# A change to a kernel

A Trainium2 kernel in Tile. Each change is traced through the code before it is run; then its result is given, and at the end why.

## The inputs

The reference program's inputs, by name, type and shape:

~~~text
x: float32 [4, 1024, 512]
ctx_1024: float32 [4, 1024, 512]
L0_xattn_Wq: float32 [512, 512]
L0_xattn_Wk: float32 [512, 512]
L0_xattn_Wv: float32 [512, 512]
L0_xattn_bv: float32 [512]
L0_xattn_Wo: float32 [512, 512]
L0_xattn_bo: float32 [512]
L0_ffn_controller: float32 [512, 32, 4]
L0_ffn_f1: float32 [512, 32, 4, 32]
L0_ffn_bias: float32 [32, 4, 32]
L0_ffn_f2: float32 [32, 4, 32, 512]
~~~

## The kernel

This version passes the check below. Lines that stand in the diff are not repeated here, as marked.

~~~python
import math
from collections import deque
from contextlib import ExitStack
import concourse.bass as bass
import concourse.tile as tile
from concourse import mybir
from concourse.bass import ds, ts
from concourse.masks import make_identity
from concourse._compat import with_exitstack
F32 = mybir.dt.float32
BF16 = mybir.dt.bfloat16
AF = mybir.ActivationFunctionType
ALU = mybir.AluOpType
AX = mybir.AxisListType
PSUM = bass.MemoryType.PSUM
P = 128
EPS = 1e-5
NEG = -3.0e38
def layernorm_stats(nc, pool, x, n, eps_exp):
    stats = pool.tile([P, n, 6], F32, tag="ln_stats", name="ln_stats")
    mv = pool.tile([P, n, 2], F32, tag="ln_mv", name="ln_mv")
    rstd = pool.tile([P, n], F32, tag="ln_rstd", name="ln_rstd")
    for i in range(n):
        nc.vector.bn_stats(stats[:, i, :], x[:, i, :])
        nc.vector.bn_aggr(mv[:, i, :], stats[:, i, :])
    nc.vector.tensor_scalar_add(rstd, mv[:, :, 1], EPS)
# ... lines 27 to 36 stand in the diff
    R = P // HD
    HS = 512
    scale = 1.0 / math.sqrt(HD)
    NU = B * NC
    LARGE, SMALL, TURN = 0.86, 0.11, 0.2
    now, dve, act, bank = [0.0], [0.0], [0.0], [0.0]
    read = deque([0.0] * 3)
    def given(engine, cost):
        engine[0] = max(engine[0], now[0] + 0.2) + cost
        return engine[0]
    def scores_free():
        return max(read[0], read[1]) + 0.1
    def scores_given(work, engine, cost):
        now[0] = max(now[0], scores_free()) + work
        for _ in range(2):
            read.popleft()
            read.append(given(engine, cost))
    wpool = ctx.enter_context(tc.tile_pool(name="attn_w", bufs=1))
    cpool = ctx.enter_context(tc.tile_pool(name="attn_ctx", bufs=3))
    kvpool = ctx.enter_context(tc.tile_pool(name="attn_kv", bufs=3))
    qpool = ctx.enter_context(tc.tile_pool(name="attn_q", bufs=2))
    ppool = ctx.enter_context(tc.tile_pool(name="attn_p", bufs=6))
    apool = ctx.enter_context(tc.tile_pool(name="attn_acc", bufs=4))
    spool = ctx.enter_context(tc.tile_pool(name="attn_small", bufs=2))
    opool = ctx.enter_context(tc.tile_pool(name="attn_out", bufs=2))
    ps_s = ctx.enter_context(tc.tile_pool(name="ps_s", bufs=3, space=PSUM))
    ps_av = ctx.enter_context(tc.tile_pool(name="ps_av", bufs=1, space=PSUM))
    ps_m = ctx.enter_context(tc.tile_pool(name="ps_m", bufs=1, space=PSUM))
    weights = {}
    def load_weight(key, src):
        w = wpool.tile([P, NC, D], F32, tag=f"w_{key}", name=f"w_{key}")
        nc.sync.dma_start(w, src.rearrange("(c p) n -> p c n", p=P))
        weights[key] = w
    cts, xnTs = {}, {}
    def load_ctx(b, half):
        ct = cpool.tile([P, NC, HS], F32, tag="ct", name=f"ct_{b}_{half}")
        nc.sync.dma_start(ct, ctxT[b, :, ts(half, HS)].rearrange("(c p) t -> p c t", p=P))
        cts[b, half] = ct
    def load_step(b, half):
        load_ctx(b, half)
        return
        yield
    x_t = x.rearrange("b (h t p) d -> b h p t d", p=P, t=4)
    def ln_steps(b):
        held, ready = {}, {}
        def load(half):
            if half == 0:
                xnTs[b] = qpool.tile([P, NC, S], F32, tag="xnT", name=f"xnT_{b}", bufs=1)
            xt = qpool.tile([P, 4, D], F32, tag="xt", name=f"xt_{b}_{half}", bufs=1)
            nc.sync.dma_start(xt, x_t[b, half])
            held[half] = xt
        def center(t):
            half, i = divmod(t, 4)
# ... lines 90 to 98 stand in the diff
            if t % 4 < 3:
                center(t + 1)
            xn = ready.pop(t)
            px = ps_m.tile([P, NC, P], F32, tag="pm", name=f"px_{b}_{t}")
            for c in range(NC):
                nc.tensor.transpose(px[:, c, :], xn[:, ts(c, P)], ident)
            yield 4 * SMALL, act, 0.6
            nc.scalar.copy(xnTs[b][:, :, ts(t, P)], px)
        return load, center, step
    ks, vs, qs = {}, {}, {}
    def kq_steps(u):
        b, hc = divmod(u, NC)
        def k_step(half):
            if half == 0:
                ks[u] = kvpool.tile([P, S], F32, tag="kT", name=f"kT_{u}")
            pk = ps_m.tile([P, HS], F32, tag="pm", name=f"pk_{u}_{half}")
            for c in range(NC):
                nc.tensor.matmul(
                    pk, lhsT=weights["k"][:, c, ts(hc, P)], rhs=cts[b, half][:, c, :],
                    start=(c == 0), stop=(c == NC - 1),
                )
                yield (LARGE,) if c < NC - 1 else (LARGE, act, 0.6)
            nc.scalar.copy(ks[u][:, ts(half, HS)], pk)
        def q_step(half):
            if half == 0:
                qs[u] = kvpool.tile([P, S], F32, tag="qT", name=f"qT_{u}")
            pq = ps_m.tile([P, HS], F32, tag="pm", name=f"pq_{u}_{half}")
            for c in range(NC):
                nc.tensor.matmul(
                    pq, lhsT=weights["q"][:, c, ts(hc, P)], rhs=xnTs[b][:, c, ts(half, HS)],
                    start=(c == 0), stop=(c == NC - 1),
                )
                yield (LARGE,) if c < NC - 1 else (LARGE, act, 0.6)
            nc.scalar.activation(qs[u][:, ts(half, HS)], pq, AF.Copy, scale=scale)
        return [q_step(0), q_step(1)], [k_step(0), k_step(1)]
    def v_steps(u):
        b, hc = divmod(u, NC)
        def v_step(half):
            if half == 0:
                vs[u] = kvpool.tile([P, NT, P], F32, tag="v", name=f"v_{u}", bufs=2)
            pv = ps_m.tile([P, 4, P], F32, tag="pm", name=f"pv_{u}_{half}")
            for t in range(4):
                for c in range(NC):
                    nc.tensor.matmul(
                        pv[:, t, :], lhsT=cts[b, half][:, c, ts(t, P)],
                        rhs=weights["v"][:, c, ts(hc, P)],
                        start=(c == 0), stop=(c == NC - 1),
                    )
                yield (LARGE,) if t < 3 else (LARGE, dve, 0.7)
            nc.vector.tensor_tensor(
                vs[u][:, ts(half, 4), :], pv,
                bv_sb[:, ts(hc, P)].unsqueeze(1).to_broadcast([P, 4, P]), ALU.add,
# ... lines 151 to 169 stand in the diff
            )
# ... lines 171 to 177 stand in the diff
        nc.gpsimd.memset(m, 0.0)
        nc.gpsimd.affine_select(
            out=m, in_=m, compare_op=ALU.is_ge, fill=NEG, base=base,
            pattern=[[-(P + 2), P]], channel_multiplier=P + 1,
        )
        masks.append(m)
# ... lines 184 to 198 stand in the diff
        nc.vector.memset(m, 0.0)
        mxs_tiles.append(m)
    nms, mxTs = {}, {}
    pieces = [(i, c0, min(HS, (i + 1) * P - c0)) for i in range(NT) for c0 in range(0, (i + 1) * P, HS)]
    def score_piece(u, k):
        i, c0, n = pieces[k]
        kT, qT = ks[u], qs[u]
        half = i // 4
        if (u, half) not in nms:
            nms[u, half] = spool.tile([P, 2, 4, R], F32, tag=f"nm{half}", name=f"nm_{u}_{half}")
        nm = nms[u, half]
        scs = [
            ps_s.tile([P, 2, HS], F32, tag="sc", name=f"sc_{u}_{k}_{g}") for g in range(2)
        ]
        diag = c0 + n == (i + 1) * P
        for r in range(R):
            rr = ds(r * HD, HD)
            nc.tensor.matmul(
                scs[r // 2][:, r % 2, :n], lhsT=qT[rr, ts(i, P)], rhs=kT[rr, ds(c0, n)],
                start=True, stop=not diag,
            )
        if diag:
            for r in range(R):
                nc.tensor.matmul(
                    scs[r // 2][:, r % 2, ds(n - P, P)], lhsT=ident16,
                    rhs=masks[0 if i == 0 else 1], start=False, stop=True,
                )
        scores_given(LARGE * n / HS + (0.45 if diag else 0.1), dve, 0.15 + 2.1e-3 * n)
        for g in range(2):
            nc.vector.tensor_reduce(
                nm[:, c0 // HS, i % 4, ts(g, 2)], scs[g][:, :, :n], AX.X, ALU.max, negate=True
            )
    def split_maxima(u, half):
        nm = nms.pop((u, half))
        if half == 1:
            nc.vector.tensor_tensor(nm[:, 0], nm[:, 0], nm[:, 1], ALU.min)
        mxs = mxs_tiles[half]
        n = nm[:, 0]
        nc.vector.tensor_copy(mxs[:, :, :, 0], n)
        rest = spool.tile([P, 4, R], F32, tag="rest", name=f"rest_{u}_{half}")
        nc.vector.tensor_tensor(rest, n, mxs[:, :, :, 0], ALU.subtract)
        nc.vector.tensor_copy(mxs[:, :, :, 1], rest)
        nc.vector.tensor_tensor(rest, rest, mxs[:, :, :, 1], ALU.subtract)
        nc.vector.tensor_copy(mxs[:, :, :, 2], rest)
        given(dve, 1.0)
        yield None
        pt = ps_m.tile([P, 4, P], BF16, tag="pm", name=f"pmx_{u}_{half}")
        for i in range(4):
            nc.tensor.transpose(pt[:, i, :], mxs[:, i].rearrange("p r m -> p (r m)"), ident16)
        yield 0.3, dve, 0.4
        mxT = spool.tile([P, HS], BF16, tag=f"mxT{half}", name=f"mxT_{u}_{half}", bufs=1 + half)
        nc.vector.tensor_copy(mxT, pt.rearrange("p i q -> p (i q)"))
        mxTs[u, half] = mxT
    blocks = [(h, j) for h in range(2) for j in range(4 * (h + 1))]
    prs, accs, avs = {}, {}, {}
    def first_query(h, j):
        return max(0, j - 4 * h) * P
    def key_block(u, k):
        h, j = blocks[k]
        kT, qT, mxT = ks[u], qs[u], mxTs[u, h]
        q0 = first_query(h, j)
        n = HS - q0
        scs = [
            ps_s.tile([P, 2, HS], F32, tag="sc", name=f"st_{u}_{k}_{g}") for g in range(2)
        ]
        for r in range(R):
            rr = ds(r * HD, HD)
            nc.tensor.matmul(
                scs[r // 2][:, r % 2, :n], lhsT=kT[rr, ts(j, P)],
                rhs=qT[rr, ds(h * HS + q0, n)], start=True, stop=False,
            )
        for r in range(R):
            rr = ds(r * HD, HD)
            nc.tensor.matmul(
                scs[r // 2][:, r % 2, :n], lhsT=ones16[rr, :], rhs=mxT[rr, ds(q0, n)],
                start=False, stop=True,
            )
        scores_given(1.07 * n / HS + 0.22, act, 0.2 + 1.8e-3 * n)
        prs[u, k] = []
        for g in range(2):
            pr = ppool.tile([P, 2, HS], F32, tag="pr", name=f"pr_{u}_{k}_{g}")
            nc.scalar.activation(pr[:, :, :n], scs[g][:, :, :n], AF.Exp)
            if j >= 4 * h:
                d = pr[:, :, :P]
                nc.gpsimd.affine_select(
                    out=d, in_=d, compare_op=ALU.is_ge, fill=0.0, base=0 if j == 0 else -1,
                    pattern=[[0, 2], [P + 1, P]], channel_multiplier=-(P + 2),
                )
            prs[u, k].append(pr)
    def add_sums(u, k, g, engine):
        h, j = blocks[k]
        q0 = first_query(h, j)
        n = HS - q0
        pr = prs[u, k][g]
        if j == 1:
            acc = apool.tile([P, 2, HS], F32, tag="acc", name=f"acc_{u}_{h}_{g}")
            accs[u, h, g] = acc
            before = prs[u, k - 1][g]
            if q0:
                engine.tensor_copy(acc[:, :, :q0], before[:, :, :q0])
            engine.tensor_tensor(acc[:, :, q0:], before[:, :, q0:], pr[:, :, :n], ALU.add)
        elif j > 1:
            acc = accs[u, h, g][:, :, q0:]
            engine.tensor_tensor(acc, acc, pr[:, :, :n], ALU.add)
        if engine is nc.vector and j:
            given(dve, 0.1 + 2.2e-3 * n)
    def weigh_values(u, k):
        h, j = blocks[k]
        q0 = first_query(h, j)
        last = 4 * (h + 1) - 1
        if j == 0:
            avs[u, h] = ps_av.tile([P, HS], F32, tag="av", name=f"av_{u}_{h}")
        pr = prs[u, k]
        for r in range(R):
            rr = ds(r * HD, HD)
            nc.tensor.matmul(
                avs[u, h][rr, q0:], lhsT=vs[u][:, j, rr], rhs=pr[r // 2][:, r % 2, : HS - q0],
                start=(j == 0), stop=(j == last),
            )
        now[0] += LARGE * (HS - q0) / HS + 0.14
        if j == last:
            given(act, 0.6)
            raw = opool.tile([P, HS], F32, tag="raw", name=f"raw_{u}_{h}", bufs=1)
            nc.scalar.copy(raw, avs.pop((u, h)))
# ... lines 323 to 328 stand in the diff
            for r in range(R):
                nc.tensor.matmul(
                    pd[ds(r * HD, HD), :], lhsT=pick[:, g, :],
                    rhs=accs[u, h, r // 2][:, r % 2, ts(g, P)],
                    start=(g == 0), stop=(g == 3),
                )
        yield 0.9, dve, 1.0
        rd = spool.tile([P, P], F32, tag="rd", name=f"rd_{u}_{h}")
        nc.vector.reciprocal(rd, pd)
# ... lines 338 to 347 stand in the diff
    fill, soon = deque(), deque()
    open_step, owed = [None], [0.0]
    def run(step):
        for part in step:
            if part:
                now[0] += part[0]
    def advance(step):
        part = next(step, None)
        if part is None:
            return False
        now[0] += part[0]
        owed[0] -= part[0]
        if len(part) == 1:
            return True
        bank[0] = given(part[1], part[2])
        more = next(step, "end")
        if more is None:
            soon.append((now[0] + 1.5, step))
        return False
    def choose(force):
        for i in range(len(soon)):
            if soon[i][0] <= now[0] or (force and not fill):
                step = soon[i][1]
                del soon[i]
                return step
        return fill.popleft() if fill else None
    def slot(credit, until=0.0):
        owed[0] += credit
        if owed[0] > 0 or now[0] < until:
            now[0] += TURN
        while owed[0] > 0 or now[0] < until:
            if open_step[0] is None:
                if now[0] < bank[0]:
                    return
                open_step[0] = choose(False)
                if open_step[0] is None:
                    return
            if not advance(open_step[0]):
                open_step[0] = None
    def one_part():
        if open_step[0] is None:
            open_step[0] = choose(True)
        if not advance(open_step[0]):
            open_step[0] = None
    def begin(step, wait):
        next(step)
        soon.append((now[0] + wait, step))
    load_weight("q", wqT)
    ln_load, ln_center, ln_step = ln_steps(0)
    ln_load(0)
    ln_center(0)
    load_ctx(0, 0)
    load_weight("k", wkT)
    for t in range(4):
        run(ln_step(t))
    ln_load(1)
    ln_center(4)
    load_ctx(0, 1)
    load_weight("v", wvT)
    bv_sb = wpool.tile([P, D], F32, tag="bv", name="bv_sb")
    nc.sync.dma_start(bv_sb, bv.partition_broadcast(P))
# ... lines 409 to 421 stand in the diff
    next_ln = None
    for u in range(-1, NU):
        b, hc = divmod(u, NC)
# ... lines 425 to 436 stand in the diff
            next_ln[0](0)
            next_ln[1](0)
            norm = [next_ln[2](t) for t in range(4)]
            load_ctx(b + 1, 0)
        elif more and hc == 2:
            next_ln[0](1)
            next_ln[1](4)
# ... lines 444 to 453 stand in the diff
                score_piece(u + 1, k)
                if k == 4:
                    begin(split_maxima(u + 1, 0), 3.0)
                if k == STEPS - 1:
                    begin(split_maxima(u + 1, 1), 3.0)
            weighed = False
            slot(total / (2 * STEPS), scores_free() if u >= 0 else 0.0)
            if u >= 0 and len(pending) == LAG and now[0] < scores_free():
                pending.popleft()()
                weighed = True
            if u >= 0:
                h, j = blocks[k]
                while (u, h) not in mxTs:
                    one_part()
                key_block(u, k)
            if sums:
                sums.popleft()()
            if len(pending) == LAG and not weighed:
                pending.popleft()()
            if u >= 0:
                def add(u=u, k=k):
                    add_sums(u, k, 0, nc.vector)
                def weigh(u=u, k=k):
                    weigh_values(u, k)
                    h, j = blocks[k]
                    if j == 4 * (h + 1) - 1:
                        soon.append((now[0], normalize(u, h)))
                add_sums(u, k, 1, nc.gpsimd)
                sums.append(add)
                pending.append(weigh)
            slot(total / (2 * STEPS), scores_free() if u + 1 < NU else 0.0)
        while fill or open_step[0]:
            one_part()
    while sums:
        sums.popleft()()
    while pending:
# ... lines 490 to 499 stand in the diff
    ES, F, T = 128, 32, 32
    G = N // T
    NT = N // P
# ... lines 503 to 589 stand in the diff
                dst = disp_v[:, r, :, ts(tb, 4)]
                src = pds[r].rearrange("p t e -> p e t")
                if r % 2 == 0:
                    nc.vector.tensor_copy(dst, src)
                else:
                    nc.scalar.copy(dst, src)
        def products(c, disp, f1k, pi, k):
            for q in range(QB):
                nq = k * QB + q
                for j in range(4):
                    nc.tensor.matmul(
                        pi[ts(j, F), q, :],
                        lhsT=f1k[:, ds((q * 4 + j) * F, F)],
                        rhs=disp[:, 16 * (nq // 4) + 4 * j + nq % 4, :],
                        start=(c == 0 and q == 0), stop=(c == NC - 1),
                        skip_group_check=True,
                    )
        def add_bias(half, pi, k):
            for q in range(QB):
                nq = k * QB + q
                nc.scalar.activation(
                    inner[:, nq, ts(half, GH)], pi[:, q, :], AF.Relu, bias=bias_sb[:, nq : nq + 1],
                )
        stages = [(half, c) for half in range(2) for c in range(NC)]
        before, pis = None, None
        order = {mybir.EngineType.PE, mybir.EngineType.DVE, mybir.EngineType.Activation}
        with tc.manual_schedule(engines=order):
# ... lines 617 to 622 stand in the diff
                        for k in range(4)
# ... lines 624 to 641 stand in the diff
        out_v = out.rearrange("(a t p) d -> a p t d", p=P, t=4)
        def evict(on_vector, dst, src):
            if on_vector:
                nc.vector.tensor_copy(dst, src)
            else:
                nc.scalar.copy(dst, src)
        def second_layer(dq, m, y):
            f2t = f2pool.tile([P, 4, DW], F32, tag="f2", name=f"f2_{dq}_{m}")
            nc.sync.dma_start(f2t, f2[dq, m])
            pys = [ps_y.tile([G, 4, DW], F32, tag="py", name=f"py_{dq}_{m}_{j}") for j in range(4)]
            for i in range(4):
                for j in range(4):
                    nc.tensor.matmul(
                        pys[j][:, i, :], lhsT=inner[ts(j, F), 4 * m + i, :],
                        rhs=f2t[ts(j, F), i, :], start=True, stop=True,
                    )
            for j in range(4):
                evict(
                    j == 0 or (j == 2 and dq == 0), y[:, :, ds(16 * m + 4 * j, 4)],
                    pys[j].rearrange("g i d -> g d i"),
                )
        def turn(dq, k, y, yT):
            pt = ps_y.tile([ES, 4, G], F32, tag="py", name=f"pt_{dq}_{k}")
            for i in range(4):
                nc.tensor.transpose(pt[:, i, :], y[:, 4 * k + i, :], ident)
            evict(k % 2 == 0, yT[:, :, ts(k, 4)], pt.rearrange("e i g -> e g i"))
        def combine(dq, a, yT):
            xt = xpool.tile([P, 4, DW], F32, tag="xr", name=f"xr_{dq}_{a}")
            nc.sync.dma_start(xt, x2_v[a, :, :, ts(dq, DW)])
            po = ps_o.tile([P, 4, DW], F32, tag="po", name=f"po2_{dq}_{a}")
            for i in range(4):
# ... lines 673 to 679 stand in the diff
            nc.gpsimd.dma_start(out_v[a, :, :, ts(dq, DW)], xt)
        yT = None
        order = {mybir.EngineType.PE, mybir.EngineType.DVE, mybir.EngineType.Activation}
        with tc.manual_schedule(engines=order):
            for dq in range(DQ + 1):
                before = yT
                if dq < DQ:
                    y = ypool.tile([G, DW, ES], F32, tag="y", name=f"y_{dq}")
                for m in range(NM):
                    if dq < DQ:
                        second_layer(dq, m, y)
                    if dq:
                        combine(dq - 1, m, before)
                if dq < DQ:
                    yT = ypool.tile([ES, G, DW], F32, tag="yT", name=f"yT_{dq}")
                    for k in range(DW // 4):
                        turn(dq, k, y, yT)
@with_exitstack
def xattn_ffn(ctx: ExitStack, tc, x, ctxT, wqT, wkT, wvT, bv, woT, bo, ctrl, f1, biasT, f2, tie, out):
    nc = tc.nc
    B, S, D = x.shape
    N = B * S
    cpool = ctx.enter_context(tc.tile_pool(name="consts", bufs=1))
    dram = ctx.enter_context(tc.tile_pool(name="scratch", bufs=1, space=bass.MemoryType.DRAM))
    ident = cpool.tile([P, P], F32, tag="ident", name="ident")
    make_identity(nc, ident)
    ident16 = cpool.tile([P, P], BF16, tag="ident16", name="ident16")
    nc.vector.tensor_copy(ident16, ident)
    mhalf = cpool.tile([P, 4], F32, tag="mhalf", name="mhalf")
# ... lines 709 to 717 stand in the diff
    from concourse.bass_utils import run_bass_kernel_spmd
    a = {k.replace("L0_", ""): np.asarray(v) for k, v in inputs.items()}
    B, S, D = a["x"].shape
    tie = np.arange(32, dtype=np.float32) * (np.float32(1e-6) / np.float32(31))
    arrays = {
        "x": a["x"],
        "ctxT": a["ctx_1024"].transpose(0, 2, 1),
        "wqT": a["xattn_Wq"].T,
        "wkT": a["xattn_Wk"].T,
        "wvT": a["xattn_Wv"].T,
        "bv": a["xattn_bv"],
        "woT": a["xattn_Wo"].T,
        "bo": a["xattn_bo"],
        "ctrl": a["ffn_controller"].reshape(D, 8, 4, 4).transpose(0, 1, 3, 2).reshape(D, 128),
        "f1": a["ffn_f1"].reshape(D, 4096),
        "biasT": a["ffn_bias"].reshape(32, 128).T,
        "f2": a["ffn_f2"].reshape(8, 4, 128, 4, 128).transpose(3, 0, 2, 1, 4),
        "tie": np.broadcast_to(tie, (128, 32)),
    }
    arrays = {f"in_{k}_dram": np.ascontiguousarray(v) for k, v in arrays.items()}
    nc = bacc.Bacc("TRN2", target_bir_lowering=False, num_devices=1)
    args = [
        nc.dram_tensor(k, v.shape, mybir.dt.from_np(v.dtype), kind="ExternalInput").ap()
        for k, v in arrays.items()
    ]
    out = nc.dram_tensor("out_dram", (B * S, D), F32, kind="ExternalOutput").ap()
    with tile.TileContext(nc) as tc:
        xattn_ffn(tc, *args, out)
    r = run_bass_kernel_spmd(nc, [arrays], core_ids=[0])
    return r.results[0]["out_dram"].reshape(B, S, D)
~~~

## The check

Each version is built for the chip and then run in the instruction-level simulator with its race detector on. The run must end, and the outputs must be finite and agree with the reference within bounds. A version can fail by a data race, a semaphore race, a deadlock, NaN or inf, wrong values, a read of memory that it has not written, or a refusal by the build. The simulator fills memory that was never written with NaN and refuses most reads of bytes that still belong to an earlier tile. Tile gives a tile its slot at its first write; tiles of one tag take their slots in the order in which the code first writes them, while other ready work may be reordered; a deadlock over slots is found when the kernel is built.

## Change 1, to the kernel above

~~~diff
--- before.py
+++ after.py
@@ -27,10 +27,13 @@
     nc.gpsimd.tensor_tensor(rstd, rstd, eps_exp[:, :n], ALU.pow)
     return mv, rstd
 @with_exitstack
-def attention_phase(ctx: ExitStack, tc, consts, x, ctxT, wqT, wkT, wvT, bv, woT, bo, x2_dram):
+def attention_phase(
+    ctx: ExitStack, tc, consts, x, ctxT, wqT, wkT, wvT, bv, woT, bo, ctrl, tie, x2_dram, routed
+):
     nc = tc.nc
     ident, ident16, mhalf = consts
     B, D, S = ctxT.shape
+    ES, T = 128, 32
     HD = 32
     NC = D // P
     NT = S // P
@@ -90,9 +93,9 @@
             if i == 0:
                 held[half] = (held[half], *layernorm_stats(nc, spool, held[half], 4, mhalf))
             xt, mv, rstd = held[half]
-            xn = qpool.tile([P, D], F32, tag="xn", name=f"xn_{b}_{t}")
+            xn = xt[:, i, :]
             nc.vector.tensor_scalar(
-                xn, xt[:, i, :], mv[:, i, 0:1], rstd[:, i : i + 1], ALU.subtract, ALU.mult
+                xn, xn, mv[:, i, 0:1], rstd[:, i : i + 1], ALU.subtract, ALU.mult
             )
             ready[t] = xn
         def step(t):
@@ -151,19 +154,33 @@
             )
         return [v_step(0), v_step(1)]
     atTs = {}
-    residuals = {}
+    residuals, rows, turned, chosen = {}, {}, {}, {}
+    tail = [False]
+    def single(name):
+        if tail[0]:
+            return ps_s.tile([P, 2, HS], F32, tag="sc", name=name)[:, 0, :]
+        return ps_m.tile([P, HS], F32, tag="pm", name=name)
     def load_residual(b, t):
         xt = opool.tile([P, D], F32, tag="xr", name=f"xr_{b}_{t}", bufs=3)
         nc.sync.dma_start(xt, x[b, ts(t, P), :])
         nc.gpsimd.tensor_tensor(xt, xt, bo_sb, ALU.add)
         residuals[b, t] = xt
-    def o_step(b, t, pool=ps_m, tag="pm", ahead=None):
+    def normalize_row(b, t):
+        xt, mv, rstd = rows.pop((b, t))
+        xn = opool.tile([P, D], F32, tag="xn2", name=f"xn2_{b}_{t}", bufs=1)
+        nc.vector.tensor_scalar(xn, xt, mv[:, 0, 0:1], rstd[:, 0:1], ALU.subtract, ALU.mult)
+        nc.sync.dma_start(routed[b // 2][0][ds((b % 2) * S + t * P, P), :], xn)
+        rows[b, t] = xn
+    def o_step(b, t):
         if (b, t) not in residuals:
             load_residual(b, t)
-        if ahead:
-            load_residual(*ahead)
-        po = pool.tile([P, D], F32, tag=tag, name=f"po_{b}_{t}")
+        if t + 1 < NT:
+            load_residual(b, t + 1)
+        po = single(f"po_{b}_{t}")
         for c in range(NC):
+            if c == NC - 1 and t:
+                normalize_row(b, t - 1)
+                given(dve, 0.5)
             nc.tensor.matmul(
                 po, lhsT=atTs[b * NC + c][:, ts(t, P)], rhs=weights["o"][:, c, :],
                 start=(c == 0), stop=(c == NC - 1),
@@ -171,7 +188,68 @@
             yield (LARGE,) if c < NC - 1 else (LARGE, dve, 0.7)
         xt = residuals.pop((b, t))
         nc.vector.tensor_tensor(xt, po, xt, ALU.add)
-        nc.gpsimd.dma_start(x2_dram[ds(b * S + t * P, P), :], xt)
+        nc.sync.dma_start(x2_dram[ds(b * S + t * P, P), :], xt)
+        rows[b, t] = (xt, *layernorm_stats(nc, spool, xt.unsqueeze(1), 1, mhalf))
+        given(dve, 1.0)
+    def turn_step(b, t):
+        if t == NT - 1:
+            normalize_row(b, t)
+        if t % 2 == 0:
+            turned[b, t // 2] = opool.tile([P, NC, 2 * P], F32, tag="xnT2", name=f"xnT2_{b}_{t}", bufs=1)
+        px = single(f"px2_{b}_{t}").rearrange("p (c q) -> p c q", c=NC)
+        xn = rows.pop((b, t))
+        for c in range(NC):
+            nc.tensor.transpose(px[:, c, :], xn[:, ts(c, P)], ident)
+        yield 4 * SMALL, act, 0.6
+        nc.scalar.copy(turned[b, t // 2][:, :, ts(t % 2, P)], px)
+    def choose_step(b, p):
+        pl = single(f"pl_{b}_{p}")[:, : 2 * P]
+        xnT = turned.pop((b, p))
+        for c in range(NC):
+            nc.tensor.matmul(
+                pl, lhsT=ctrl_sb[:, c, :], rhs=xnT[:, c, :], start=(c == 0), stop=(c == NC - 1)
+            )
+            if c % 2:
+                yield (LARGE,) if c < NC - 1 else (LARGE, dve, 0.4)
+        ng = 2 * P // T
+        lg = opool.tile([ES, ng, T], F32, tag="lg", name=f"lg_{b}_{p}", bufs=1)
+        mx = spool.tile([ES, ng], F32, tag="mx", name=f"mx_{b}_{p}")
+        nc.vector.tensor_tensor(
+            lg, pl.rearrange("e (g t) -> e g t", t=T),
+            tie_sb.unsqueeze(1).to_broadcast([ES, ng, T]), ALU.add,
+        )
+        nc.vector.tensor_reduce(mx, lg, AX.X, ALU.max)
+        nc.vector.tensor_tensor(lg, lg, mx.unsqueeze(2).to_broadcast([ES, ng, T]), ALU.is_equal)
+        given(dve, 0.9)
+        chosen[b, p] = lg.rearrange("e g t -> e (g t)")
+        nc.sync.dma_start(routed[b // 2][2][:, ds((b % 2) * S + p * 2 * P, 2 * P)], chosen[b, p])
+    def back_step(b, p):
+        pp = single(f"pp_{b}_{p}")[:, : 2 * ES].rearrange("p (i e) -> p i e", i=2)
+        lg = chosen.pop((b, p))
+        for i in range(2):
+            nc.tensor.transpose(pp[:, i, :], lg[:, ts(i, P)], ident)
+        yield 2 * SMALL, act, 0.4
+        perm = opool.tile([P, 2, ES], F32, tag="perm", name=f"perm_{b}_{p}", bufs=1)
+        nc.scalar.copy(perm, pp)
+        nc.sync.dma_start(
+            routed[b // 2][1][ds((b % 2) * S + p * 2 * P, 2 * P), :].rearrange(
+                "(i p) e -> p i e", p=P
+            ),
+            perm,
+        )
+    def row_steps(b):
+        steps = []
+        for t in range(NT + 1):
+            if t < NT:
+                steps.append((4 * LARGE, o_step(b, t)))
+            if t:
+                steps.append((4 * SMALL, turn_step(b, t - 1)))
+            if t and t % 2 == 0:
+                steps.append((2 * LARGE, choose_step(b, t // 2 - 1)))
+            if t > 2 and t % 2 == 1:
+                steps.append((2 * SMALL, back_step(b, t // 2 - 1)))
+        steps.append((2 * SMALL, back_step(b, NT // 2 - 1)))
+        return steps
     masks = []
     for name, base in (("first", 0), ("strict", -1)):
         m = wpool.tile([P, P], BF16, tag=f"mask_{name}", name=f"mask_{name}")
@@ -184,15 +262,12 @@
     ones16 = wpool.tile([P, P], BF16, tag="ones16", name="ones16")
     nc.gpsimd.memset(ones16, 1.0)
     pick = wpool.tile([P, 4, HD], F32, tag="pick", name="pick")
-    spread = wpool.tile([P, 4, P], F32, tag="spread", name="spread")
     nc.gpsimd.memset(pick, 0.0)
     for g in range(4):
         for m in range(g, HD, 4):
             nc.gpsimd.memset(pick[:, g, m : m + 1], 1.0)
-        nc.vector.tensor_copy(
-            spread[:, g, :].rearrange("p (r m) -> p r m", m=HD),
-            ident.rearrange("p (r m) -> p r m", m=HD)[:, :, g : g + 1].to_broadcast([P, R, HD]),
-        )
+    ctrl_sb = wpool.tile([P, NC, ES], F32, tag="ctrl", name="ctrl_sb")
+    tie_sb = wpool.tile([P, T], F32, tag="tie", name="tie_sb")
     mxs_tiles = []
     for n in range(2):
         m = wpool.tile([P, 4, R, HD], BF16, tag=f"mxs{n}", name=f"mxs{n}")
@@ -323,6 +398,13 @@
             avs[u, h] = raw
         if k:
             prs.pop((u, k - 1), None)
+    def new_atT(u):
+        i = u - (NU - 2)
+        if i < 0:
+            return opool.tile([P, S], F32, tag="atT", name=f"atT_{u}", bufs=6)
+        if i == 0:
+            atTs["last"] = qpool.tile([P, NC, S], F32, tag="xnT", name="atT_last", bufs=1)
+        return atTs["last"][:, i, :]
     def normalize(u, h):
         pd = ps_m.tile([P, P], F32, tag="pm", name=f"pd_{u}_{h}")
         for g in range(4):
@@ -338,10 +420,16 @@
         yield None
         pb = ps_m.tile([P, 4, P], F32, tag="pm", name=f"pb_{u}_{h}")
         for g in range(4):
-            nc.tensor.matmul(pb[:, g, :], lhsT=spread[:, g, :], rhs=rd, start=True, stop=True)
+            for r in range(R):
+                rr = ds(r * HD, HD)
+                nc.tensor.matmul(
+                    pb[rr, g, :],
+                    lhsT=ident[rr, ds(r * HD + g, 1)].to_broadcast([HD, HD]),
+                    rhs=rd[rr, :], start=True, stop=True,
+                )
         yield 4 * 2 * SMALL, dve, 0.7
         if h == 0:
-            atTs[u] = opool.tile([P, S], F32, tag="atT", name=f"atT_{u}", bufs=7)
+            atTs[u] = new_atT(u)
         nc.vector.tensor_tensor(
             atTs[u][:, ts(h, HS)], avs.pop((u, h)), pb.rearrange("p g q -> p (g q)"), ALU.mult
         )
@@ -409,13 +497,13 @@
     bo_sb = wpool.tile([P, D], F32, tag="bo", name="bo_sb")
     nc.sync.dma_start(bo_sb, bo.partition_broadcast(P))
     load_weight("o", woT)
+    nc.sync.dma_start(ctrl_sb, ctrl.rearrange("(c p) e -> p c e", p=P))
+    nc.sync.dma_start(tie_sb, tie)
     for t in range(4, NT):
         run(ln_step(t))
     for steps in kq_steps(0):
         for step in steps:
             run(step)
-    def o_todo(b, t0, t1):
-        return [o_step(b, t, ahead=(b, t + 1) if t + 1 < NT else None) for t in range(t0, t1)]
     STEPS = len(blocks)
     LAG = 2
     pending, sums = deque(), deque()
@@ -425,12 +513,17 @@
         q_todo, k_todo = kq_steps(u + 2) if u + 2 < NU else ([], [])
         v_todo = v_steps(u + 1) if u + 1 < NU else []
         more = 0 <= b < B - 1
-        rows = []
+        todo = []
         if b > 0:
             if hc == 0:
                 load_residual(b - 1, 0)
-            ends = (4, 6, 8, 8) if more else (2, 4, 8, 8)
-            rows = o_todo(b - 1, ends[hc - 1] if hc else 0, ends[hc])
+                row_todo = deque(row_steps(b - 1))
+                row_cost = sum(c for c, _ in row_todo)
+                row_done = row_before = 0.0
+            share = ((0.5, 0.9, 1.0, 1.0) if more else (0.15, 0.4, 0.7, 1.0))[hc]
+            while row_todo and row_done + row_todo[0][0] <= share * row_cost + 1e-6:
+                row_done += row_todo[0][0]
+                todo.append(row_todo.popleft()[1])
         norm = []
         if more and hc == 1:
             next_ln = ln_steps(b + 1)
@@ -444,10 +537,13 @@
             norm = [next_ln[2](t) for t in range(4, NT)]
         if more and hc == 2:
             fill.extend(q_todo[:1] + norm + v_todo + [load_step(b + 1, 1)])
-            fill.extend(q_todo[1:] + k_todo + rows)
+            fill.extend(q_todo[1:] + k_todo + todo)
         else:
-            fill.extend(q_todo + v_todo + k_todo + norm + rows)
-        total = 4 * LARGE * (len(fill) - len(norm)) + 4 * SMALL * len(norm) + 4.0
+            fill.extend(q_todo + v_todo + k_todo + norm + todo)
+        total = 4 * LARGE * (len(q_todo) + len(k_todo) + len(v_todo)) + 4 * SMALL * len(norm) + 4.0
+        if b > 0:
+            total += row_done - row_before
+            row_before = row_done
         owed[0] = 0.0
         for k in range(STEPS):
             if u + 1 < NU:
@@ -490,10 +586,12 @@
         pending.popleft()()
     while soon or open_step[0]:
         one_part()
-    for t in range(NT):
-        run(o_step(B - 1, t, ps_s, "sc", (B - 1, t + 1) if t + 1 < NT else None))
+    tail[0] = True
+    load_residual(B - 1, 0)
+    for _, step in row_steps(B - 1):
+        run(step)
 @with_exitstack
-def ffn_phase(ctx: ExitStack, tc, consts, x2_dram, ctrl, f1, biasT, f2, tie, out):
+def ffn_phase(ctx: ExitStack, tc, consts, x2_dram, routed, f1, biasT, f2, out):
     nc = tc.nc
     ident, _, mhalf = consts
     N, D = x2_dram.shape
@@ -503,87 +601,50 @@
     NC = D // P
     NQ = ES // 4
     GH = G // 2
-    keep = ctx.enter_context(tc.tile_pool(name="ffn_keep", bufs=1))
-    permT = keep.tile([ES, N], F32, tag="permT", name="permT")
+    TH = NT // 2
+    keep = ctx.enter_context(tc.tile_pool(name="ffn_keep", bufs=1, reuse_waits="tile"))
     inner = keep.tile([P, NQ, G], F32, tag="inner", name="inner")
     bias_sb = keep.tile([P, NQ], F32, tag="bias", name="bias_sb")
     nc.sync.dma_start(bias_sb, biasT)
     with ExitStack() as first:
-        rows = first.enter_context(tc.tile_pool(name="ffn_rows", bufs=1))
-        xn = rows.tile([P, NT, D], F32, tag="xn2", name="xn2")
-        perm = rows.tile([P, NT, ES], F32, tag="perm", name="perm")
-        with ExitStack() as routing:
-            rpool = routing.enter_context(tc.tile_pool(name="ffn_route", bufs=2))
-            rw = routing.enter_context(tc.tile_pool(name="ffn_route_w", bufs=1))
-            ps_x = routing.enter_context(tc.tile_pool(name="ps_x", bufs=3, space=PSUM))
-            ps_l = routing.enter_context(tc.tile_pool(name="ps_l", bufs=2, space=PSUM))
-            ctrl_sb = rw.tile([P, NC, ES], F32, tag="ctrl", name="ctrl_sb")
-            nc.sync.dma_start(ctrl_sb, ctrl.rearrange("(c p) e -> p c e", p=P))
-            tie_sb = rw.tile([P, T], F32, tag="tie", name="tie_sb")
-            nc.sync.dma_start(tie_sb, tie)
-            NB = 4
-            for q in range(NT // NB):
-                xt = rpool.tile([P, NB, D], F32, tag="xt", name=f"xt2_{q}")
-                nc.sync.dma_start(
-                    xt, x2_dram[ts(q, NB * P), :].rearrange("(t p) d -> p t d", p=P)
-                )
-                mv, rstd = layernorm_stats(nc, rpool, xt, NB, mhalf)
-                xnT = rpool.tile([P, NC, NB * P], F32, tag="xnT", name=f"xnT2_{q}")
-                for i in range(NB):
-                    t = q * NB + i
-                    nc.vector.tensor_scalar(
-                        xn[:, t, :], xt[:, i, :], mv[:, i, 0:1], rstd[:, i : i + 1],
-                        ALU.subtract, ALU.mult,
-                    )
-                    px = ps_x.tile([P, NC, P], F32, tag="px", name=f"px2_{t}")
-                    for c in range(NC):
-                        nc.tensor.transpose(px[:, c, :], xn[:, t, ts(c, P)], ident)
-                    nc.scalar.copy(xnT[:, :, ts(i, P)], px)
-                pl = ps_l.tile([ES, NB * P], F32, tag="pl", name=f"pl_{q}")
-                for c in range(NC):
-                    nc.tensor.matmul(
-                        pl, lhsT=ctrl_sb[:, c, :], rhs=xnT[:, c, :],
-                        start=(c == 0), stop=(c == NC - 1),
-                    )
-                ng = NB * P // T
-                lg = rpool.tile([ES, ng, T], F32, tag="lg", name=f"lg_{q}")
-                nc.vector.tensor_tensor(
-                    lg, pl.rearrange("e (g t) -> e g t", t=T),
-                    tie_sb.unsqueeze(1).to_broadcast([ES, ng, T]), ALU.add,
-                )
-                mx = rpool.tile([ES, ng], F32, tag="mx", name=f"mx_{q}")
-                nc.vector.tensor_reduce(mx, lg, AX.X, ALU.max)
-                nc.vector.tensor_tensor(
-                    permT[:, ts(q, NB * P)].rearrange("e (g t) -> e g t", t=T), lg,
-                    mx.unsqueeze(2).to_broadcast([ES, ng, T]), ALU.is_equal,
-                )
-                pp = ps_x.tile([P, NB, ES], F32, tag="px", name=f"pp_{q}")
-                for i in range(NB):
-                    nc.tensor.transpose(pp[:, i, :], permT[:, ts(q * NB + i, P)], ident)
-                nc.scalar.copy(perm[:, ts(q, NB), :], pp)
-        dpool = first.enter_context(tc.tile_pool(name="ffn_disp", bufs=2))
-        f1pool = first.enter_context(tc.tile_pool(name="ffn_f1", bufs=6))
-        ps_d = first.enter_context(tc.tile_pool(name="ps_d", bufs=4, space=PSUM))
-        ps_i = first.enter_context(tc.tile_pool(name="ps_i", bufs=4, space=PSUM))
-        TH = NT // 2
+        rpool = first.enter_context(tc.tile_pool(name="ffn_rows", bufs=2, reuse_waits="tile"))
+        f1pool = first.enter_context(tc.tile_pool(name="ffn_f1", bufs=6, reuse_waits="tile"))
+        dpool = first.enter_context(tc.tile_pool(name="ffn_disp", bufs=2, reuse_waits="tile"))
+        ps_d = first.enter_context(
+            tc.tile_pool(name="ps_d", bufs=4, space=PSUM, reuse_waits="tile")
+        )
+        ps_i = first.enter_context(
+            tc.tile_pool(name="ps_i", bufs=4, space=PSUM, reuse_waits="tile")
+        )
         QB = NQ // 4
+        perms = []
+        for half in range(2):
+            perm = rpool.tile([P, TH, ES], F32, tag="perm", name=f"perm_{half}")
+            nc.sync.dma_start(perm, routed[half][1].rearrange("(t p) e -> p t e", p=P))
+            perms.append(perm)
+        def load_rows(half, c):
+            xn = rpool.tile([P, TH, P], F32, tag="xn", name=f"xn_{half}_{c}")
+            nc.sync.dma_start(
+                xn, routed[half][0][:, ts(c, P)].rearrange("(t p) d -> p t d", p=P)
+            )
+            return xn
         def load_f1(half, c, k):
             f1k = f1pool.tile([P, QB * P], F32, tag="f1", name=f"f1_{half}_{c}_{k}")
             nc.sync.dma_start(f1k, f1[ts(c, P), ts(k, QB * P)])
             return f1k
-        def dispatch(half, c, disp, tb):
+        def dispatch(half, c, xn, disp, tb):
             disp_v = disp.rearrange("p e (r t) -> p r e t", r=4)
             pds = [
                 ps_d.tile([P, 4, ES], F32, tag="pd", name=f"pd_{half}_{c}_{tb}_{r}")
                 for r in range(4)
             ]
             for i in range(4):
-                t = half * TH + tb * 4 + i
+                t = tb * 4 + i
                 for r in range(4):
                     nc.tensor.matmul(
                         pds[r][:, i, :],
-                        lhsT=xn[ts(r, T), t, ts(c, P)],
-                        rhs=perm[ts(r, T), t, :],
+                        lhsT=xn[ts(r, T), t, :],
+                        rhs=perms[half][ts(r, T), t, :],
                         start=True, stop=True,
                     )
             for r in range(4):
@@ -617,6 +678,7 @@
             for half, c in stages + [(None, None)]:
                 if c is not None:
                     disp = dpool.tile([P, ES, GH], F32, tag="disp", name=f"disp_{half}_{c}")
+                    xn = load_rows(half, c)
                 if before and before[1] == 0:
                     pis = [
                         ps_i.tile([P, QB, GH], F32, tag="pi", name=f"pi_{before[0]}_{k}")
@@ -624,18 +686,27 @@
                     ]
                 for k in range(4):
                     if c is not None:
-                        dispatch(half, c, disp, k)
+                        dispatch(half, c, xn, disp, k)
                     if before:
                         products(before[1], before[2], load_f1(before[0], before[1], k), pis[k], k)
                         if before[1] == NC - 1:
                             add_bias(before[0], pis[k], k)
                 before = (half, c, disp)
     with ExitStack() as second:
-        f2pool = second.enter_context(tc.tile_pool(name="ffn_f2", bufs=6))
-        ypool = second.enter_context(tc.tile_pool(name="ffn_y", bufs=1))
-        xpool = second.enter_context(tc.tile_pool(name="ffn_x", bufs=4))
-        ps_y = second.enter_context(tc.tile_pool(name="ps_y", bufs=6, space=PSUM))
-        ps_o = second.enter_context(tc.tile_pool(name="ps_o", bufs=2, space=PSUM))
+        f2pool = second.enter_context(tc.tile_pool(name="ffn_f2", bufs=6, reuse_waits="tile"))
+        ypool = second.enter_context(tc.tile_pool(name="ffn_y", bufs=1, reuse_waits="tile"))
+        xpool = second.enter_context(tc.tile_pool(name="ffn_x", bufs=4, reuse_waits="tile"))
+        ps_y = second.enter_context(
+            tc.tile_pool(name="ps_y", bufs=6, space=PSUM, reuse_waits="tile")
+        )
+        ps_o = second.enter_context(
+            tc.tile_pool(name="ps_o", bufs=2, space=PSUM, reuse_waits="tile")
+        )
+        permTs = []
+        for half in range(2):
+            permT = ypool.tile([ES, N // 2], F32, tag=f"permT{half}", name=f"permT_{half}")
+            nc.sync.dma_start(permT, routed[half][2])
+            permTs.append(permT)
         DQ, NM = f2.shape[0], f2.shape[1]
         DW = D // DQ
         x2_v = x2_dram.rearrange("(a t p) d -> a p t d", p=P, t=4)
@@ -673,7 +744,7 @@
                 t = 4 * a + i
                 for r in range(4):
                     nc.tensor.matmul(
-                        po[ts(r, T), i, :], lhsT=permT[:, ds(t * P + r * T, T)],
+                        po[ts(r, T), i, :], lhsT=permTs[t // TH][:, ds((t % TH) * P + r * T, T)],
                         rhs=yT[:, (t // 16) * GH + r * 16 + t % 16, :], start=True, stop=True,
                     )
             nc.vector.tensor_tensor(xt, po, xt, ALU.add)
@@ -709,9 +780,22 @@
     nc.gpsimd.memset(mhalf, -0.5)
     consts = (ident, ident16, mhalf)
     x2_dram = dram.tile([N, D], F32, tag="x2d", name="x2_dram")
-    with tc.manual_schedule(engines={mybir.EngineType.PE, mybir.EngineType.DVE, mybir.EngineType.Activation, mybir.EngineType.Pool}):
-        attention_phase(tc, consts, x, ctxT, wqT, wkT, wvT, bv, woT, bo, x2_dram)
-    ffn_phase(tc, consts, x2_dram, ctrl, f1, biasT, f2, tie, out)
+    routed = [
+        (
+            dram.tile([N // 2, D], F32, tag=f"xn2d{half}", name=f"xn2_dram{half}"),
+            dram.tile([N // 2, P], F32, tag=f"permd{half}", name=f"perm_dram{half}"),
+            dram.tile([P, N // 2], F32, tag=f"permTd{half}", name=f"permT_dram{half}"),
+        )
+        for half in range(2)
+    ]
+    engines = {
+        mybir.EngineType.PE, mybir.EngineType.DVE, mybir.EngineType.Activation, mybir.EngineType.Pool
+    }
+    with tc.manual_schedule(engines=engines):
+        attention_phase(
+            tc, consts, x, ctxT, wqT, wkT, wvT, bv, woT, bo, ctrl, tie, x2_dram, routed
+        )
+    ffn_phase(tc, consts, x2_dram, routed, f1, biasT, f2, out)
 def kernel(**inputs):
     import numpy as np
     import concourse.bacc as bacc
~~~

### Trace

1. The diff, hunk by hunk:
   - Signature: `ctrl, tie, routed` enter attention, with `ES, T = 128, 32`.
   - `center`: `xn = xt[:, i, :]`, normalized in place; tag `xn` is gone.
   - Row steps: new tags `xn2`, `xnT2`, `lg`, `perm`, `mx`; `single` takes `pm`, or `sc` in the tail; writes to `routed`.
   - `spread` is removed; `ctrl` and `tie` tiles are added.
   - `new_atT`: tag `atT` goes from `bufs=7` to `bufs=6`; the last two units use the `xnT` slot.
   - `pb` is built from 16 matmuls on 32-row slices of `ident`.
   - Row work is shared out by `share` instead of `ends`.
   - The tail runs `row_steps(B - 1)`.
   - FFN: routing removed, rows and permutations loaded from DRAM, `reuse_waits="tile"`.
   - Caller: six DRAM tiles.

2. Sizes. `HS = 512` and two halves give S = 1024, NT = 8; `reshape(D, 8, 4, 4)` beside `[ES, 4, G]` tiles gives G = 128, so N = 4096 and B = 4. NC = 4 makes D = 512 and NU = 16.

3. Does in-place centering destroy anything still needed? `layernorm_stats` runs at i = 0 before the first write, and row i is written only after. `ln_load(1)` refills the one `xt` slot, so it must follow the transposes of t = 3. At start, `run(ln_step(t))` for t = 0..3 stands before it; later, `while fill or open_step[0]` at the end of each unit drains the steps. Tile orders the DMA after the readers. Closed.

4. SBUF sum for attention, in bytes per partition.
   - Weights: 32768 + bv, bo 4096 + masks 512 + ones 256 + pick 512 + ctrl 2048 + tie 128 + mxs 2048 = 42368.
   - ct 24576; kv 32768; xnT + xt 24576; pr 24576; acc 16384.
   - Small pool: 2 × 1024 + mxT 3072 = 5120.
   - Out pool: xr 6144 + raw 2048 + atT 24576 + xn2 2048 + xnT2 4096 + lg 1024 + perm 1024 = 40960. Constants 800.
   - Total 212128. The Trainium skill's SBUF page gives about 208 KiB usable. The fit leaves about 700 bytes on the printed tiles.

5. PSUM: `sc` 3 × 2 banks, `av` 1, `pm` 1 make 8. In the tail `single` takes the first bank of an `sc` tile; widths are at most 512 fp32. Within limits.

6. `atT_last` shares tag `xnT`, bufs 1, with `xnT_3`. Its first write is in `normalize(14, 0)`, during u = 14. The last readers of `xnT_3` are the q steps of unit 15, queued at u = 13 by `kq_steps(u + 2)` and drained at that unit's end. The order holds.

7. Tag `atT`, now six slots. Which tiles live at u = 6 (b = 1, hc = 2)? `atT_0..3` are read by every `o_step(0, t)`, t = 0..7, through `atTs[b * NC + c]`. `atT_4` and `atT_5` are waiting for batch 1's rows. All six slots are taken until `o_step(0, 7)` is done. `new_atT(6)` has i = 6 − 14 < 0, so it asks for a seventh tile under the tag. In the earlier code `bufs=7` covered exactly this one.

8. When is `o_step(0, 7)` traced? Costs: o 3.44, turn 0.44, choose 1.72, back 0.22; `row_cost` = 27.52 + 3.52 + 6.88 + 0.88 = 38.8. Running sums:
   - o0 3.44; o1 6.88, turn0 7.32
   - o2, turn1, choose0: 12.92
   - o3, turn2, back0: 17.02
   - o4, turn3, choose1: 22.62
   - o5, turn4, back1: 26.72
   - o6, turn5, choose2: 32.32
   - o7: 35.76

   At hc = 1 the bound is 0.9 × 38.8 = 34.92. The test `row_done + row_todo[0][0] <= share * row_cost` fails for o7, so o7 moves to u = 6.

9. Where in u = 6? The branch `more and hc == 2` fills `q_todo[:1] + norm + v_todo + load`, then `q_todo[1:] + k_todo + todo`. Ahead of o7 stand 3.44 + 1.76 + 6.88 + 3.44 + 6.88 = 22.4 units. Is `normalize(6, 0)` before or after that? `total` = 20.64 + 1.76 + 4 + 6.48 = 32.88, so each of the 24 slots earns 1.37. `weigh(k=3)` is popped at k = 5 (LAG 2) and appends `normalize(6, 0)` to `soon`, due at once. `choose` takes due entries of `soon` before `fill`. Its second part is due 1.5 later, so the `atT_6` write is traced around k = 6 or 7. By the end of k = 6, 14 slots have earned 19.2, and part of that goes to `split_maxima` and `normalize` steps themselves. So o7 lies behind.

10. Could the `until` argument run `fill` faster? It spends extra only while the modelled PE waits for scores. A full key block costs ACT 2 × 1.12 = 2.24 while PE has about 2.9 of its own work plus 2.74 of fill per trip. PE is the busier side, so there is little extra. `one_part` at k = 4 waits for `mxTs[6, 1]`, begun at the end of u = 5 and long due. The order of step 9 stands.

11. The wait cycle. The write `nc.vector.tensor_tensor(atTs[u][:, ts(h, HS)], avs.pop((u, h)), pb..., ALU.mult)` for u = 6, h = 0 is `atT_6`'s first write and needs a slot. The first to come free belongs to `atT_0..3`, after the matmuls of `po_0_7`. That tile comes from `single`, which is `ps_m` tag `pm` while `tail[0]` is False, with one buffer. `pb_6_0` holds that buffer, and it is released only by the very write that waits. Tiles of a tag are first written in code order, so `po_0_7` cannot go ahead of `pb_6_0`. Neither can move. In addition, DVE keeps the written order under `manual_schedule`, so later score reductions stall behind it and the `sc` slots run out. The cycle needs no unlucky timing. u = 10 would repeat it.

12. Remaining places.
   - `pb[rr, g, :]`: operands start at 32r on both sides, K = M = 32. `ident` column 32r + g, broadcast, selects `rd` row 32r + g; the row and column tiles agree.
   - `turn_step(b, t)` for t < 7 comes after `o_step(b, t + 1)`, which calls `normalize_row(b, t)`; t = 7 calls it itself. `rows` is filled in time.
   - `xr` bufs 3: at most residual t + 1, residual t and row t − 1 live. It fits.
   - FFN reads of `routed` follow tracked DRAM writes; the internals of `reuse_waits` are not printed.

13. Weighing: the shapes, space and new reads close on the lines quoted. The certain fault is the `atT` slot cycle between `normalize(6, 0)` and `o_step(0, 7)`, which should be found when the kernel is built. The forecast is a deadlock; what remains open is the modelled order in step 9, which has a margin of more than one trip.

Verdict before the run: it deadlocks (chance of passing: 9 in 100).

### Result

The version deadlocked.

~~~text
DeadlockException: Deadlock detected!
Tile xr_1_1_5828 (needed by I-5829, InstDMACopy from kernel.py::165) is waiting for a slot of tag 'xr' of pool 'attn_out' (bufs=3); all of that tag's slots are held by xr_0_6_4111, xr_0_7_4144, xr_1_0_5400.
Tile xt_3_1_6788 (needed by I-6789, InstDMACopy from kernel.py::89) is waiting for a slot of tag 'xt' of pool 'attn_q' (bufs=1); all of that tag's slots are held by xt_3_0_6077.
Tile ct_3_1_7209 (needed by I-7210, InstDMACopy from kernel.py::76) is waiting for a slot of tag 'ct' of pool 'attn_ctx' (bufs=3); all of that tag's slots are held by ct_2_0_3486, ct_2_1_4602, ct_3_0_6093.
Tile atT_6_4588 (needed by I-4589, InstTensorTensor from kernel.py::433) is waiting for a slot of tag 'atT' of pool 'attn_out' (bufs=6); all of that tag's slots are held by atT_0_868, atT_1_1408, atT_2_2019, atT_3_2598, atT_4_3166, atT_5_3858.
Tile pq_8_1_4604 (needed by I-4605, InstMatmult from kernel.py::130) is waiting for a slot of tag 'pm' of pool 'ps_m' (bufs=1); all of that tag's slots are held by pb_6_0_4571.
If the tiles on a line above must be live at the same time, raise bufs= for their tag or give some of them another tag.
  line 828, in kernel: with tile.TileContext(nc) as tc:
~~~

## Trying a fix

Steps 7, 8 and 11 found this fault. The message has `atT_6` waiting while `atT_0` to `atT_5` hold all `bufs=6`, and `pb_6_0` holding `pm`, with `pq_8_1` queued behind it. The repair must trace `o_step(0, 7)` before u = 6; a seventh slot's 4096 bytes exceed step 4's margin of about 700.

~~~diff
--- before.py
+++ after.py
@@ -521,5 +521,5 @@
                 row_cost = sum(c for c, _ in row_todo)
                 row_done = row_before = 0.0
-            share = ((0.5, 0.9, 1.0, 1.0) if more else (0.15, 0.4, 0.7, 1.0))[hc]
+            share = ((0.5, 1.0, 1.0, 1.0) if more else (0.15, 0.4, 0.7, 1.0))[hc]
             while row_todo and row_done + row_todo[0][0] <= share * row_cost + 1e-6:
                 row_done += row_todo[0][0]
~~~

All rows of batch 0 are now traced and drained by the end of u = 5, and those of batch 1 by the end of u = 9, so `atT_6` and `atT_10` wait only on earlier work. Batch 3 keeps its shares: `atT_8` to `atT_13` fill six slots and the last two units use `xnT`. No space is added. The row tags keep their order; the risk left is a hidden second fault, such as the unprinted effect of `reuse_waits`. Chance of passing: 84 in 100.

The patched version passed the check.

The run confirms that the build ends and the outputs agree within bounds; the patched version was not run on a chip. The patch cures the fault, keeps six slots, and gives up the row work that was left as filler for u = 6 and u = 10. "The repair must trace `o_step(0, 7)` before u = 6" is too strong: before `atT_6`'s first write is enough, so `todo` might also stand earlier in the `hc == 2` fill, which was not run.

## Why change 1 failed

When all slots of a tag are held, a tile's first write can go only if the last use of some tile holding one can finish without anything that waits for that write. Here the last use of `atT_0` to `atT_3` needs `po_0_7`, whose tag `pm` is held by `pb_6_0` until that write has read it. Before the change `bufs=7` protected these lines: the tile of the new unit had a slot of its own while the last rows of the earlier batch were traced in that same unit, as `ends` had it.

On a chip. The build stops while the instructions are being ordered, so no program exists and nothing reaches a chip.

The trace in hindsight. Step 8 decided it, and steps 9 and 11 close the cycle. Recounted: the row cost, the work ahead, `total`, the credit per slot and the space total of 212128 bytes hold.

The first result settles the doubt in steps 9 and 10 over the modelled order. It also fits B = 4 from step 2: batch 3 tiles are named, so B is at least 4. The end of step 11's account is not borne out where it says that the `sc` slots run out: no `sc` tile is listed as waiting, and the tensor engine's work is listed as stopped at `pq_8_1`, for want of `pm`. Step 11's claim that u = 10 would repeat the cycle was not run: the patched version moves the rows of that batch as well. In step 2 the value G = 128 holds, but the two shapes quoted there give only ES = 128; the index `(t // 16) * GH + r * 16 + t % 16`, with four values of `r`, is what gives GH = 64 and so G = 128. The pass of the patched version also bears out that steps 3, 4, 5, 6 and 12 left no second fault that this check finds.

To carry over. When a change lowers `bufs` for a tag and also moves by a cost share the step that last reads those tiles, sum the costs up to that step to see whether it is traced before the first write of the tile that needs the freed slot, and in either case check that nothing it needs, the slots of its own tiles included, waits for that write.
